# Reworked start-up of the fused decoder layer: low-half split of the first K weights, chunked weight reload, interleaved input projection, early activation-table load

A Trainium2 kernel in raw Bass, reviewed for correctness before it was run.

## The reference

~~~python
import numpy as np
import jax
import jax.numpy as jnp
def _softmax(x, axis=-1):
    return jax.nn.softmax(x, axis=axis)
def _gelu(x):
    return jax.nn.gelu(x, approximate=True)
def _silu(x):
    return jax.nn.silu(x)
def _sigmoid(x):
    return jax.nn.sigmoid(x)
def _layernorm(x, axis=-1, eps=1e-05):
    m = jnp.mean(x, axis=axis, keepdims=True)
    v = jnp.var(x, axis=axis, keepdims=True)
    return (x - m) / jnp.sqrt(v + eps)
def _scatter_add(tgt, idx, src, axis=0):
    return tgt.at[idx].add(src)
def _segment_sum(src, seg, n):
    return jax.ops.segment_sum(src, seg, n)
kernel_name = 'mk_decoder_preln_d1_seqx_r8_d7a0a1'
def setup_inputs(seed: int=0):
    np.random.seed(seed)
    _w = jnp.asarray
    def _rec_inputs():
        import jax
        import jax.numpy as jnp
        _rk = jax.random.key(seed)
        x = 7.22e-05 + 1 * jax.random.normal(jax.random.fold_in(_rk, 1), (8, 128, 512), jnp.float32)
        _lenS = 128 - jax.random.randint(jax.random.fold_in(_rk, 7), (8,), 0, max(1, 128 // 4) + 1, jnp.int32)
        _lenS2 = 128 - jax.random.randint(jax.random.fold_in(_rk, 8), (8,), 0, max(1, 128 // 4) + 1, jnp.int32)
        _ctx_4096P = jax.random.normal(jax.random.fold_in(_rk, 11), (8, 16, 512), jnp.float32)
        _ctx_4096c = jax.random.dirichlet(jax.random.fold_in(_rk, 511), 0.3 * jnp.ones((16,), jnp.float32), (8, 128))
        _ctx_4096t = jnp.einsum('bsk,bkd->bsd', _ctx_4096c, _ctx_4096P)
        _ctx_4096t = _ctx_4096t * jax.lax.rsqrt(jnp.mean(jnp.square(_ctx_4096t)) + 1e-12) * 0.953939
        ctx_4096 = 4.13588e-05 + 0.999923 * (_ctx_4096t + 0.3 * jax.random.normal(jax.random.fold_in(_rk, 611), (8, 128, 512), jnp.float32))
        _validS = jnp.arange(128)[None, :] < _lenS[:, None]
        _validS2 = jnp.arange(128)[None, :] < _lenS2[:, None]
        _causal = jnp.tril(jnp.ones((128, 128), dtype=bool))
        mask_BxSxS2_bk0 = jnp.logical_not(jnp.broadcast_to(_validS2[:, None, :], (8, 128, 128)))
        return (x, ctx_4096, mask_BxSxS2_bk0)
    x, ctx_4096, mask_BxSxS2_bk0 = _rec_inputs()
    def _L0_attn_setup():
        import jax, jax.numpy as jnp
        import numpy as np
        import math
        D_MODEL = 256
        D_STATE = 16
        EXPAND = 2
        D_INNER = D_MODEL * EXPAND
        DT_RANK = math.ceil(D_MODEL / 16)
        BATCH, SEQ_LEN = (2, 64)
        key = jax.random.key(seed)
        ks = jax.random.split(key, 6)
        x = jax.random.normal(ks[0], (BATCH, SEQ_LEN, D_INNER), dtype=jnp.float32)
        A_log = jnp.log(jax.random.uniform(ks[1], (D_INNER, D_STATE), minval=0.5, maxval=16.0, dtype=jnp.float32))
        D = jnp.ones((D_INNER,), dtype=jnp.float32)
        x_proj_w = 0.02 * jax.random.normal(ks[2], (DT_RANK + 2 * D_STATE, D_INNER), dtype=jnp.float32)
        dt_init_std = DT_RANK ** (-0.5)
        dt_proj_w = jax.random.uniform(ks[3], (D_INNER, DT_RANK), minval=-dt_init_std, maxval=dt_init_std, dtype=jnp.float32)
        dt = jnp.exp(jax.random.uniform(ks[4], (D_INNER,), dtype=jnp.float32) * (math.log(0.1) - math.log(0.001)) + math.log(0.001))
        dt = jnp.clip(dt, 0.0001, None)
        dt_proj_b = dt + jnp.log(-jnp.expm1(-dt))
        return {'x': x, 'A_log': A_log, 'D': D, 'x_proj_w': x_proj_w, 'dt_proj_w': dt_proj_w, 'dt_proj_b': dt_proj_b}
    _L0_attn_all = _L0_attn_setup()
    _L0_attn_in = {k: v for k, v in _L0_attn_all.items() if k in ('A_log', 'D', 'x_proj_w', 'dt_proj_w', 'dt_proj_b')}
    del _L0_attn_all
    def _L0_xattn_setup():
        import jax, jax.numpy as jnp
        import numpy as np
        B, LQ, LK, D, H, DH = (2, 128, 128, 512, 32, 128)
        EPS = 1e-05
        def _rmsnorm(x, weight):
            var = jnp.mean(jnp.square(x), axis=-1, keepdims=True)
            return x * jax.lax.rsqrt(var + EPS) * weight
        key = jax.random.key(seed)
        ks = jax.random.split(key, 8)
        scale = 0.02
        return {'hidden_states': jax.random.normal(ks[0], (B, LQ, D), jnp.float32), 'key_value_states': jax.random.normal(ks[1], (B, LK, D), jnp.float32), 'attention_mask': jax.random.randint(ks[2], (B, LQ, LK), 0, 2) > 0, 'position_bias': jax.random.normal(ks[3], (H, LQ, LK), jnp.float32), 'ln_weight': jnp.ones((D,), jnp.float32), 'w_q': jax.random.normal(ks[4], (H * DH, D), jnp.float32) * scale, 'w_k': jax.random.normal(ks[5], (H * DH, D), jnp.float32) * scale, 'w_v': jax.random.normal(ks[6], (H * DH, D), jnp.float32) * scale, 'w_out': jax.random.normal(ks[7], (D, H * DH), jnp.float32) * scale}
    _L0_xattn_all = _L0_xattn_setup()
    _L0_xattn_in = {k: v for k, v in _L0_xattn_all.items() if k in ('position_bias', 'ln_weight', 'w_q', 'w_k', 'w_v', 'w_out')}
    del _L0_xattn_all
    def _L0_ffn_setup():
        import jax, jax.numpy as jnp
        import numpy as np
        B_SZ, S, D_IN, D_OUT = (4, 512, 512, 512)
        E, R = (16, 16)
        key = jax.random.key(seed)
        ks = jax.random.split(key, 6)
        x = jax.random.normal(ks[0], (B_SZ, S, D_IN), dtype=jnp.float32)
        W = jax.random.normal(ks[1], (D_OUT, D_IN), dtype=jnp.float32) * (1.0 / np.sqrt(D_IN))
        b = jax.random.normal(ks[2], (D_OUT,), dtype=jnp.float32) * 0.01
        A = jax.random.normal(ks[3], (E, R, D_IN), dtype=jnp.float32) * (1.0 / np.sqrt(D_IN))
        Bw = jax.random.normal(ks[4], (E, D_OUT, R), dtype=jnp.float32) * (1.0 / np.sqrt(R))
        probs = jax.random.uniform(ks[5], (E,), dtype=jnp.float32)
        probs = probs / jnp.sum(probs)
        return {'x': x, 'W': W, 'b': b, 'A': A, 'B': Bw, 'probs': probs}
    _L0_ffn_all = _L0_ffn_setup()
    _L0_ffn_in = {k: v for k, v in _L0_ffn_all.items() if k in ('W', 'b', 'A', 'B', 'probs')}
    del _L0_ffn_all
    return {'x': x, 'ctx_4096': ctx_4096, 'mask_BxSxS2_bk0': mask_BxSxS2_bk0, 'L0_attn_A_log': _L0_attn_in['A_log'], 'L0_attn_D': _L0_attn_in['D'], 'L0_attn_x_proj_w': _L0_attn_in['x_proj_w'], 'L0_attn_dt_proj_w': _L0_attn_in['dt_proj_w'], 'L0_attn_dt_proj_b': _L0_attn_in['dt_proj_b'], 'L0_xattn_position_bias': _L0_xattn_in['position_bias'], 'L0_xattn_ln_weight': _L0_xattn_in['ln_weight'], 'L0_xattn_w_q': _L0_xattn_in['w_q'], 'L0_xattn_w_k': _L0_xattn_in['w_k'], 'L0_xattn_w_v': _L0_xattn_in['w_v'], 'L0_xattn_w_out': _L0_xattn_in['w_out'], 'L0_ffn_W': _L0_ffn_in['W'], 'L0_ffn_b': _L0_ffn_in['b'], 'L0_ffn_A': _L0_ffn_in['A'], 'L0_ffn_B': _L0_ffn_in['B'], 'L0_ffn_probs': _L0_ffn_in['probs']}
def reference(x, ctx_4096, mask_BxSxS2_bk0, L0_attn_A_log, L0_attn_D, L0_attn_x_proj_w, L0_attn_dt_proj_w, L0_attn_dt_proj_b, L0_xattn_position_bias, L0_xattn_ln_weight, L0_xattn_w_q, L0_xattn_w_k, L0_xattn_w_v, L0_xattn_w_out, L0_ffn_W, L0_ffn_b, L0_ffn_A, L0_ffn_B, L0_ffn_probs):
    import jax
    import jax.numpy as jnp
    def _L0_attn_ref(x, A_log, D, x_proj_w, dt_proj_w, dt_proj_b):
        import jax, jax.numpy as jnp
        import numpy as np
        import math
        D_MODEL = 256
        D_STATE = 16
        EXPAND = 2
        D_INNER = D_MODEL * EXPAND
        DT_RANK = math.ceil(D_MODEL / 16)
        BATCH, SEQ_LEN = (2, 64)
        A = -jnp.exp(A_log)
        xp = jnp.einsum('bld,rd->blr', x, x_proj_w)
        dt_in = xp[..., :DT_RANK]
        B = xp[..., DT_RANK:DT_RANK + D_STATE]
        C = xp[..., DT_RANK + D_STATE:]
        dt = jax.nn.softplus(jnp.einsum('blr,dr->bld', dt_in, dt_proj_w) + dt_proj_b)
        dA = jnp.exp(dt[..., None] * A)
        dBx = dt[..., None] * B[:, :, None, :] * x[..., None]
        def step(h, inp):
            dA_t, dBx_t, C_t = inp
            h = dA_t * h + dBx_t
            y = jnp.einsum('bdn,bn->bd', h, C_t)
            return (h, y)
        h0 = jnp.zeros((x.shape[0], D_INNER, D_STATE), dtype=x.dtype)
        _, ys = jax.lax.scan(step, h0, (jnp.moveaxis(dA, 1, 0), jnp.moveaxis(dBx, 1, 0), jnp.moveaxis(C, 1, 0)))
        y = jnp.moveaxis(ys, 0, 1) + D * x
        return y
    def _L0_xattn_ref(hidden_states, key_value_states, attention_mask, position_bias, ln_weight, w_q, w_k, w_v, w_out):
        import jax, jax.numpy as jnp
        import numpy as np
        B, LQ, LK, D, H, DH = (2, 128, 128, 512, 32, 128)
        EPS = 1e-05
        def _rmsnorm(x, weight):
            var = jnp.mean(jnp.square(x), axis=-1, keepdims=True)
            return x * jax.lax.rsqrt(var + EPS) * weight
        x = _rmsnorm(hidden_states, ln_weight)
        b, lq, _ = x.shape
        lk = key_value_states.shape[1]
        h_q = (x @ w_q.T).reshape(b, lq, H, DH)
        h_k = (key_value_states @ w_k.T).reshape(b, lk, H, DH)
        h_v = (key_value_states @ w_v.T).reshape(b, lk, H, DH)
        score = jnp.einsum('bqhd,bkhd->bhqk', h_q, h_k)
        score = score + position_bias[None]
        m = attention_mask[:, None]
        score = jnp.where(m, score, -jnp.inf)
        score = jax.nn.softmax(score, axis=-1)
        score = jnp.where(m, score, 0.0)
        attn = jnp.einsum('bhqk,bkhd->bqhd', score, h_v).reshape(b, lq, H * DH)
        out = attn @ w_out.T
        return hidden_states + out
    def _L0_ffn_ref(x, W, b, A, B, probs):
        import jax, jax.numpy as jnp
        import numpy as np
        B_SZ, S, D_IN, D_OUT = (4, 512, 512, 512)
        E, R = (16, 16)
        out = jnp.einsum('bsd,od->bso', x, W) + b
        h = jnp.einsum('bsd,erd->bser', x, A)
        contrib = jnp.einsum('bser,e,eor->bso', h, probs, B)
        return out + contrib
    x = x + _L0_attn_ref(_layernorm(x, axis=-1), L0_attn_A_log, L0_attn_D, L0_attn_x_proj_w, L0_attn_dt_proj_w, L0_attn_dt_proj_b)
    x = x + _L0_xattn_ref(_layernorm(x, axis=-1), ctx_4096, mask_BxSxS2_bk0, L0_xattn_position_bias, L0_xattn_ln_weight, L0_xattn_w_q, L0_xattn_w_k, L0_xattn_w_v, L0_xattn_w_out)
    x = x + _L0_ffn_ref(_layernorm(x, axis=-1), L0_ffn_W, L0_ffn_b, L0_ffn_A, L0_ffn_B, L0_ffn_probs)
    return x
_drawn_inputs = setup_inputs
def setup_inputs(seed=0):
    import zlib
    import numpy as np
    out = dict(_drawn_inputs(seed))
    spreads = {'L0_attn_D': (1.0, 0.2), 'L0_xattn_ln_weight': (1.0, 0.6)}
    factors = {'L0_attn_A_log': 5.424,
     'L0_attn_x_proj_w': 2.738,
     'L0_attn_dt_proj_w': 8.0,
     'L0_attn_dt_proj_b': 3.828,
     'L0_ffn_b': 29.916,
     'L0_ffn_probs': 3.138}
    for name, (base, spread) in spreads.items():
        noise = np.random.default_rng([zlib.crc32(name.encode()), seed]).standard_normal(out[name].shape)
        drawn = base * np.exp(spread * noise) if base else spread * noise
        out[name] = jnp.asarray(drawn.astype(out[name].dtype))
    for name, factor in factors.items():
        out[name] = (out[name] * factor).astype(out[name].dtype)
    return out
~~~

## The kernel before

This version passed the check below.

Parts that the change does not touch are left out, as marked.

~~~python
from contextlib import ExitStack
import concourse.bass as bass
from concourse import mybir
F32 = mybir.dt.float32
F32R = mybir.dt.float32r
BF16 = mybir.dt.bfloat16
U8 = mybir.dt.uint8
ALU = mybir.AluOpType
ACT = mybir.ActivationFunctionType
AX_X = mybir.AxisListType.X
P = 128
B = 8
S = 128
D = 512
C = D // P
T = B * S
H = 32
N = 16
R = 16
RX = R + 2 * N
G = 4
NG = H // G
HB = B // 2
HT = HB * S
KP = 2 * G
V_LN2 = 4
K_LN2 = 2
WARM = 24
KZ = 5
STEPS = 2 * H
TRI = 3
SCANS = N // TRI
REST = N - TRI * SCANS
J = TRI * C
E = 16
ER = E * 16 // P
EPS = 1e-5
MASKED = -1e30
def decoder_layer(nc, a):
    k_dram = nc.dram_tensor("k_scratch", (STEPS, P, HT), F32, kind="Internal").ap()
    v_dram = nc.dram_tensor("v_scratch", (STEPS, P, HT), F32, kind="Internal").ap()
    xp_dram = nc.dram_tensor("xp_scratch", (2, N, T), F32, kind="Internal").ap()
    v_dram_g = v_dram.rearrange("(q h) p x -> q p h x", h=G)
    with ExitStack() as whole:
        def sb(stack, name, shape, dt=F32, side="left"):
            return stack.enter_context(nc.sbuf_tensor(name, shape, dt, side=side))
        acc = whole.enter_context(nc.psum_tensor("acc", [P, 4, 512], F32))
        misc = whole.enter_context(nc.psum_tensor("misc", [P, 4, 512], F32))
# ... lines 49 to 80 left out
        with ExitStack() as scan:
# ... lines 82 to 89 left out
            dtb = sb(scan, "dtb", [P, C])
            xpw = sb(scan, "xpw", [P, C, RX])
            dtw = sb(scan, "dtw", [R, D])
            maskraw = sb(scan, "maskraw", [P, B, S], U8)
# ... lines 94 to 101 left out
        wo_lo = [sb(whole, f"wo_lo{i}", [P, D], F32R) for i in pair]
        k_sb = [sb(whole, f"k_sb{i}", [P, HT]) for i in pair]
        v_sb = [sb(whole, f"v_sb{i}", [P, HB, P]) for i in pair]
        q_sb = [sb(whole, f"q_sb{i}", [P, HT]) for i in pair]
        prob = [sb(whole, f"prob{i}", [P, HB, S]) for i in pair]
        pt_sb = [sb(whole, f"pt_sb{i}", [P, HB, S]) for i in pair]
        bias = [sb(whole, f"bias{i}", [P, S]) for i in pair]
        bm = [sb(whole, f"bm{i}", [P, HB, S]) for i in pair]
        negm = [sb(whole, f"negm{i}", [P, HB]) for i in pair]
        psum = [sb(whole, f"psum{i}", [P, HB]) for i in pair]
        rec = [sb(whole, f"rec{i}", [P, HB]) for i in pair]
        ot_hi = [sb(whole, f"ot_hi{i}", [P, HT], F32R) for i in pair]
        ot_lo = [sb(whole, f"ot_lo{i}", [P, HT], F32R) for i in pair]
        w_tok = w[:, :, :].rearrange("p c (h d) -> p (c h) d", d=D)
        xp_sb = base[:, 0:2, :].rearrange("p h t -> p (h t)")
        ctx_raw = base[:, :, :].rearrange("p (c h) t -> p c (h t)", c=C)
        def sem(name):
            return whole.enter_context(nc.semaphore(name))
        x_in = [sem(f"x_in{i}") for i in range(2)]
        ctx_in = [sem(f"ctx_in{i}") for i in range(C)]
        params_in, x_again, wraw_in = sem("params_in"), sem("x_again"), sem("wraw_in")
        k_stored = [sem(f"k_stored{i}") for i in range(2)]
        v_stored = [sem(f"v_stored{i}") for i in range(2)]
        xp_stored = sem("xp_stored")
        bc_in = [sem(f"bc_in{i}") for i in range(TRI)]
        wq_in = [sem(f"wq_in{i}") for i in pair]
        wo_in = [sem(f"wo_in{i}") for i in pair]
        kb_in = [sem(f"kb_in{i}") for i in pair]
        v_in = [sem(f"v_in{i}") for i in pair]
        ffn_in, out_stored = sem("ffn_in"), sem("out_stored")
        ident_set, ident_done, mask_done = sem("ident_set"), sem("ident_done"), sem("mask_done")
        ctx_hi_done, ctx_lo_done = sem("ctx_hi_done"), sem("ctx_lo_done")
        w_hi_done, w_lo_done = sem("w_hi_done"), sem("w_lo_done")
        k_done, k_evac, v_done, v_evac = sem("k_done"), sem("k_evac"), sem("v_done"), sem("v_evac")
        ln_var, ln_log, ln_exp = sem("ln_var"), sem("ln_log"), sem("ln_exp")
        ln1_done = sem("ln1_done")
        xt_ps, xt_evac, xp_ps, xp_evac, dt_ps = sem("xt_ps"), sem("xt_evac"), sem("xp_ps"), sem("xp_evac"), sem("dt_ps")
        sp_max, sp_abs, sp_exp = sem("sp_max"), sem("sp_abs"), sem("sp_exp")
        sp_log, sp_v, sp_done, u_done = sem("sp_log"), sem("sp_v"), sem("sp_done"), sem("u_done")
        a_exp, a_neg = sem("a_exp"), sem("a_neg")
        y_ready, da_free, da_ready = sem("y_ready"), sem("da_free"), sem("da_ready")
        dbx_done, prod_done = sem("dbx_done"), sem("prod_done")
        yt_ps, x1_done, zn_done, zt_ps = sem("yt_ps"), sem("x1_done"), sem("zn_done"), sem("zt_ps")
        z_hi_done, z_lo_done = sem("z_hi_done"), sem("z_lo_done")
        wq_hi_done, wq_lo_done = sem("wq_hi_done"), sem("wq_lo_done")
        wo_hi_done, wo_lo_done = sem("wo_hi_done"), sem("wo_lo_done")
        q_done, q_evac, s_done, sb_done = sem("q_done"), sem("q_evac"), sem("s_done"), sem("sb_done")
        bm_done = sem("bm_done")
        mx_done, exp_done, rec_done, recv_done = sem("mx_done"), sem("exp_done"), sem("rec_done"), sem("recv_done")
        p_ready, t_done, pt_evac, pv_done = sem("p_ready"), sem("t_done"), sem("pt_evac"), sem("pv_done")
        ot_hi_done, ot_lo_done, o_done, x2_done = sem("ot_hi_done"), sem("ot_lo_done"), sem("o_done"), sem("x2_done")
# ... lines 153 to 179 left out
        def _(sp):
            for c in range(C):
                sp.dma_start(wraw[:, c], a["wk"][0][:, c]).then_inc(ctx_in[c], 16)
                sp.dma_start(ctx_raw[:, c], a["ctxT"][:, c]).then_inc(ctx_in[c], 16)
            for i in range(2):
                sp.dma_start(w_tok[:, HB * i:HB * (i + 1)],
                             a["x"][HB * i:HB * (i + 1)].rearrange("b t d -> t b d")).then_inc(x_in[i], 16)
            for dst, src in ((negA, "A_log"), (dskip, "D"), (dtb, "dt_b"), (xpw, "xp_w"), (dtw, "dt_w"), (lnw, "ln_w")):
                sp.dma_start(dst[:], a[src]).then_inc(params_in, 16)
            sp.dma_start(maskraw[:], a["mask"].rearrange("b q k -> q b k")).then_inc(params_in, 16)
            def k_store(g, j):
                sp.wait_ge(k_evac, KP * g + j + 1)
                sp.dma_start(k_dram[H * (j % 2) + G * g + j // 2], kst[j % 2][:]).then_inc(k_stored[j % 2], 16)
            def v_store(g, q):
                sp.wait_ge(v_evac, B * g + 2 * q + 2)
                sp.dma_start(v_dram_g[NG * (q // 2) + g, :, :, 2 * P * (q % 2):2 * P * (q % 2 + 1)],
                             vst[q % 2][:, :, :, :].rearrange("p h b d -> p h (b d)")).then_inc(v_stored[q % 2], 16)
            def load_w(w_of_group, c):
                sp.dma_start(wraw[:, c], w_of_group[:, c]).then_inc(wraw_in, 16)
            def k_group(g, more, start=3):
                for j in range(KP):
                    k_store(g, j)
                    if more and start <= j < start + C:
                        if j == start:
                            sp.wait_ge(w_lo_done, 2 * g + 1)
                        load_w(a["wk"][g + 1], j - start)
            def v_group(g, more):
                for q in range(4):
                    v_store(g, q)
                    if more and 1 <= q < 3:
                        if q == 1:
                            sp.wait_ge(w_lo_done, 2 * g + 2)
                        for c in range(2 * (q - 1), 2 * q):
                            load_w(a["wv"][g + 1], c)
            sp.wait_ge(ctx_lo_done, C)
            for c in range(C):
                load_w(a["wv"][0], c)
            k_group(0, True, KP - C)
            v_group(0, True)
            sp.wait_ge(dt_ps, C)
            sp.wait_ge(xp_stored, 16)
            sp.dma_start(base[:], a["x"].rearrange("b t d -> t b d")).then_inc(x_again, 16)
            with sp.Fori(1, SCANS + 1) as g:
                k_group(g, True)
                v_group(g, True)
            def load_wq(h, p):
                sp.dma_start(wq_raw[p][:], a["wq"][h]).then_inc(wq_in[p], 16)
            def load_kb(g, h, p):
                sp.dma_start(k_sb[p][:], k_dram[g]).then_inc(kb_in[p], 16)
                sp.dma_start(bias[p][:], a["pbias"][h]).then_inc(kb_in[p], 16)
            k_group(NG - 2, True)
            sp.wait_ge(prod_done, C * N)
            for g in range(2):
                load_wq(g, g)
            v_group(NG - 2, True)
            k_group(NG - 1, False)
            v_store(NG - 1, 0)
            for i in range(2):
                sp.wait_ge(k_stored[i], 16 * KP // 2 * NG)
            sp.wait_ge(v_stored[1], 16 * 2 * (NG - 1))
            sp.wait_ge(v_stored[0], 16 * 2 * (NG - 1) + 16)
# ... lines 241 to 283 left out
        def _(pe):
# ... lines 285 to 288 left out
            def k_part(j, bank, c):
                hd, half = slice(j // 2 * P, (j // 2 + 1) * P), slice(j % 2 * HT, (j % 2 + 1) * HT)
                return three(acc[:, bank], wk_hi[:, c, hd], wk_lo[:, c, hd], ctx_hi[:, c, half], ctx_lo[:, c, half],
                             c == 0, c == C - 1)
            def k_sum(g, j):
                pe.wait_ge(k_evac, KP * g + j - 1)
                for c in range(C):
                    mm = k_part(j, j % 2, c)
                mm.then_inc(k_done, 1)
            def v_sum(g, b, first=False):
                if not first or b >= 2:
                    pe.wait_ge(v_evac, B * g + b - 1)
                tok = slice(b * S, (b + 1) * S)
                for c in range(C):
                    mm = three(acc[:, 2 + b % 2], ctx_hi[:, c, tok], ctx_lo[:, c, tok], wv_hi[:, c], wv_lo[:, c],
                               c == 0, c == C - 1)
                mm.then_inc(v_done, 1)
            pe.wait_ge(ident_done, 1)
            for i in range(WARM):
                pe.transpose(misc[:, i % 4, 0:P], ident[:], ident[:])
            for c in range(C):
                pe.wait_ge(ctx_hi_done, c + 1)
                for j in range(4):
                    w_part, m_part = slice(j // 2 * P, (j // 2 + 1) * P), slice(j % 2 * HT, (j % 2 + 1) * HT)
                    pe.matmul(acc[:, j], wk_hi[:, c, w_part], ctx_hi[:, c, m_part], start=(c == 0), stop=False)
                pe.wait_ge(ctx_lo_done, c + 1)
                for j in range(4):
                    w_part, m_part = slice(j // 2 * P, (j // 2 + 1) * P), slice(j % 2 * HT, (j % 2 + 1) * HT)
                    pe.matmul(acc[:, j], wk_hi[:, c, w_part], ctx_lo[:, c, m_part], start=False, stop=False)
                    mm = pe.matmul(acc[:, j], wk_lo[:, c, w_part], ctx_hi[:, c, m_part], start=False, stop=(c == C - 1))
                    if c == C - 1:
                        mm.then_inc(k_done, 1)
            def k_sum_0(j):
                pe.wait_ge(k_evac, j - 3 if j < 6 else j - 1)
                for c in range(C):
                    mm = k_part(j, j % 2, c)
                mm.then_inc(k_done, 1)
            def dt_proj(c):
                if c >= 2:
                    pe.wait_ge(sp_abs, c - 1)
                for half in range(2):
                    mm = pe.matmul(misc[:, 2 * (c % 2) + half], dtw[:, c * P:(c + 1) * P],
                                   xp_sb[0:R, half * HT:(half + 1) * HT], start=True, stop=True)
                mm.then_inc(dt_ps, 1)
            def x_chunk(c):
                if c >= 2:
                    pe.wait_ge(xt_evac, c - 1)
                for b in range(B):
                    if c == 0:
                        pe.wait_ge(ln1_done, b + 1)
                    mm = pe.transpose(misc[:, 2 * (c % 2) + b // HB, b % HB * S:(b % HB + 1) * S],
                                      w_tok[:, b, c * P:(c + 1) * P], ident[:])
                mm.then_inc(xt_ps, 1)
            k_sum_0(4)
            k_sum_0(5)
            x_chunk(0)
            x_chunk(1)
            k_sum_0(6)
            x_chunk(2)
            x_chunk(3)
            k_sum_0(7)
            pe.wait_ge(params_in, 16 * 7)
            pe.wait_ge(xt_evac, C)
            for half in range(2):
                for c in range(C):
                    mm = pe.matmul(misc[0:RX, half], xpw[:, c], y[:, c, half * HT:(half + 1) * HT],
                                   start=(c == 0), stop=(c == C - 1))
            mm.then_inc(xp_ps, 1)
            pe.wait_ge(w_lo_done, 1)
            v_sum(0, 0, True)
            pe.wait_ge(xp_evac, 1)
            for c in range(2):
                dt_proj(c)
            v_sum(0, 1, True)
            for c in range(2, C):
                dt_proj(c)
            for b in range(2, B):
                v_sum(0, b, True)
            def k_group(g, js):
                pe.wait_ge(w_lo_done, 2 * g)
                for j in js:
                    k_sum(g, j)
            def v_group(g, bs=range(B)):
                pe.wait_ge(w_lo_done, 2 * g + 1)
                for b in bs:
                    v_sum(g, b)
            with pe.Fori(1, SCANS + 1) as g:
                k_group(g, range(KP))
                v_group(g)
            k_group(NG - 2, range(KP))
            pe.wait_ge(y_ready, C * N + C)
            for b in range(B):
                if b >= 4:
                    pe.wait_ge(x1_done, b - 3)
                for c in range(C):
                    mm = pe.transpose(misc[:, b % 4, c * P:(c + 1) * P], y[:, c, b * S:(b + 1) * S], ident[:])
                mm.then_inc(yt_ps, 1)
            v_group(NG - 2)
            k_group(NG - 1, range(KZ))
            for c in range(C):
                if c >= 2:
                    pe.wait_ge(z_lo_done, c - 1)
                for b in range(B):
                    if c == 0:
                        pe.wait_ge(zn_done, b + 1)
                    mm = pe.transpose(misc[:, 2 * (c % 2) + b // HB, b % HB * S:(b % HB + 1) * S],
                                      w_tok[:, b, c * P:(c + 1) * P], ident[:])
                mm.then_inc(zt_ps, 1)
                if KZ + c < KP:
                    k_sum(NG - 1, KZ + c)
                else:
                    v_group(NG - 1, [KZ + c - KP])
            v_group(NG - 1, range(KZ + C - KP, 2))
            pe.wait_ge(z_lo_done, C)
            def weff_sum_of(c):
# ... lines 404 to 420 left out
            def step(g, par, half):
# ... lines 422 to 453 left out
                if runs(g - 3):
                    h = (g - 3) % H if known(g) else 1
                    q = 1 - p
                    if known(g) and g == 3:
                        pe.wait_ge(k_evac, KP * NG)
                        pe.wait_ge(v_evac, B * NG)
                    pe.wait_ge(ot_lo_done, g - 2)
# ... lines 461 to 496 left out
        def _(act):
            def inverse_root(n, part):
                act.wait_ge(ln_var, n)
                act.activation(tmp8[:, part], var[:, part], ACT.Ln).then_inc(ln_log, 1)
                act.wait_ge(ln_log, n)
                act.activation(rstd[:, part], tmp8[:, part], ACT.Exp, scale=-0.5).then_inc(ln_exp, 1)
            def split_w(m, hi):
                act.wait_ge(wraw_in, 16 * C * m)
                act.activation(hi[:], wraw[:], ACT.Copy).then_inc(w_hi_done, 1)
            def k_copy(g, j, first=False):
                act.wait_ge(k_done, KP * g + j + 1)
                if not first or j >= 2:
                    act.wait_ge(k_stored[j % 2], 16 * (KP // 2 * g + j // 2))
                bank = j if first and j < 4 else j % 2
                act.activation(kst[j % 2][:], acc[:, bank], ACT.Copy).then_inc(k_evac, 1)
            def v_copy(g, b, first=False):
                act.wait_ge(v_done, B * g + b + 1)
# ... lines 514 to 516 left out
                act.activation(vst[q % 2][:, :, b % 2], acc[:, 2 + b % 2].rearrange("p (h d) -> p h d", d=P),
                               ACT.Copy).then_inc(v_evac, 1)
            def dA_exp(g, t, c):
                act.wait_ge(da_free, J * (g - 1) + C * t + c + 1)
# ... lines 521 to 524 left out
            def group(g, states, bc_loads, v_before, between):
                steps = [(t, c) for t in range(states) for c in range(C)]
                copies = [(k_copy, j) for j in range(KP)] + [(v_copy, b) for b in range(B)]
                for i, (copy, j) in enumerate(copies):
                    if i == 1:
                        act.wait_ge(v_done, B * g)
                        split_w(2 * g + 1, wv_hi)
                    if i == KP:
                        act.wait_ge(k_done, KP * g + KP)
                        split_w(2 * g + 2, wk_hi)
                    if i == KP + v_before:
                        between()
                    if i % 4 != 3 and steps:
                        t, c = steps.pop(0)
                        dA_exp(g, t, c)
                        if c == C - 1 and t < bc_loads:
                            load_bc(TRI * (g - 1) + t + 2, (t + 2) % TRI)
                    copy(g, j)
            def nothing():
                pass
            for c in range(C):
                act.wait_ge(ctx_in[c], 32)
                act.activation(wk_hi[:, c], wraw[:, c], ACT.Copy)
                act.activation(ctx_hi[:, c], ctx_raw[:, c], ACT.Copy).then_inc(ctx_hi_done, 1)
            for j in range(2):
                k_copy(0, j, True)
            inverse_root(1, slice(0, B))
            for j in range(2, 5):
                k_copy(0, j, True)
            split_w(1, wv_hi)
            k_copy(0, 5, True)
            def x_copy(c):
                act.wait_ge(xt_ps, c + 1)
                act.activation(y[:, c].rearrange("p (h t) -> p h t", t=HT), misc[:, 2 * (c % 2):2 * (c % 2) + 2],
                               ACT.Copy).then_inc(xt_evac, 1)
            x_copy(0)
            x_copy(1)
            k_copy(0, 6, True)
            x_copy(2)
            x_copy(3)
            k_copy(0, 7, True)
            act.wait_ge(params_in, 16 * 7)
            act.activation(negA[:], negA[:], ACT.Exp).then_inc(a_exp, 1)
            act.wait_ge(a_exp, 1)
            act.activation(negA[:], negA[:], ACT.Copy, scale=-1.0).then_inc(a_neg, 1)
            act.wait_ge(xp_ps, 1)
            act.activation(xp_sb[0:RX, :].rearrange("p (h t) -> p h t", t=HT), misc[0:RX, 0:2], ACT.Copy).then_inc(xp_evac, 1)
            act.wait_ge(xp_evac, 1)
            act.dma_start(xp_dram.rearrange("a n t -> (a n) t"), xp_sb[R:RX, :]).then_inc(xp_stored, 16)
            act.wait_ge(k_done, KP)
            split_w(2, wk_hi)
            v_copy(0, 0, True)
            def softplus_exp(c):
                act.wait_ge(sp_max, c + 1)
                act.activation(w[:, c].rearrange("p (h t) -> p h t", t=HT), misc[:, 2 * (c % 2):2 * (c % 2) + 2], ACT.Abs,
                               bias=dtb[:, c:c + 1]).then_inc(sp_abs, 1)
                act.wait_ge(sp_abs, c + 1)
                act.activation(w[:, c], w[:, c], ACT.Exp, scale=-1.0).then_inc(sp_exp, 1)
            def softplus_log(c):
                act.wait_ge(sp_exp, c + 1)
                act.activation(u[:, c], w[:, c], ACT.Ln, bias=1.0).then_inc(sp_log, 1)
            softplus_exp(0)
            softplus_exp(1)
            v_copy(0, 1, True)
            softplus_exp(2)
            softplus_exp(3)
            softplus_log(0)
            v_copy(0, 2, True)
            softplus_log(1)
            softplus_log(2)
            act.wait_ge(xp_stored, 16)
            for n in range(2):
                load_bc(n, n)
            v_copy(0, 3, True)
            softplus_log(3)
            for b in range(4, B):
                v_copy(0, b, True)
            act.wait_ge(a_neg, 1)
            with act.Fori(1, SCANS) as g:
# ... lines 604 to 609 left out
            for j in range(K_LN2):
                k_copy(g, j)
            inverse_root(3, slice(0, B))
            for j in range(K_LN2, KZ):
                k_copy(g, j)
            def split_wq(g, p):
                act.wait_ge(wq_in[p], in_count(g, p, 16))
                if not known(g) or g > 1:
                    act.wait_ge(q_done, g - 1)
                act.activation(wq_hi[p][:], wq_raw[p][:], ACT.Copy).then_inc(wq_hi_done, 1)
            def split_wo(g, p):
                act.wait_ge(wo_in[p], in_count(g, p, 16))
                if not known(g) or g > 1:
                    act.wait_ge(o_done, g - 1)
                act.activation(wo_hi[p][:], wo_raw[p][:], ACT.Copy).then_inc(wo_hi_done, 1)
            def z_split(c):
                act.wait_ge(zt_ps, c + 1)
# ... lines 627 to 636 left out
            def step(g, par, half):
                p = par % 2
                if runs(g):
                    act.wait_ge(q_done, g + 1)
                    if not known(g) or g > 1:
                        act.wait_ge(s_done, g - 1)
                    act.activation(q_sb[p][:], psQ, ACT.Copy).then_inc(q_evac, 1)
                if runs(g) and runs(g + 1):
                    split_wq(g + 1, 1 - p)
# ... lines 646 to 656 left out
                if runs(g - 2):
                    act.wait_ge(pv_done, g - 1)
                    if not known(g) or g > 3:
                        act.wait_ge(o_done, g - 3)
                    act.activation(ot_hi[p][:], psO, ACT.Copy).then_inc(ot_hi_done, 1)
                if known(g) and g == STEPS - 2:
                    inverse_root(4, slice(0, HB))
                if known(g) and g == STEPS:
                    high_weff(range(2))
            def high_weff(cs):
                for c in cs:
                    act.wait_ge(weff_sum, c + 1)
                    act.activation(weff_hi[:, c], ffn_w[:, c], ACT.Copy).then_inc(weff_hi_done, 1)
            def behind(g):
                if g <= 2:
# ... lines 672 to 675 left out
            for half in range(2):
                bank = acc if half else misc
                for c in range(C):
                    act.wait_ge(zf_ps, C * half + c + 1)
                    act.activation(zf_hi[:, c, half * HT:(half + 1) * HT], bank[:, c], ACT.Copy).then_inc(zf_hi_done, 1)
                if half == 0:
                    inverse_root(5, slice(HB, B))
        @block.vector
        def _(dve):
# ... lines 685 to 688 left out
                dve.wait_ge(dve_chain, links[0])
            def moments(tile, bs):
                for b in bs:
                    last = dve.bn_stats(stats[:, b], tile[:, b])
                link(last)
                for b in bs:
                    last = dve.bn_aggr(mv[:, b], stats[:, b])
                link(last)
            def refine(n, part):
                dve.wait_ge(ln_exp, n)
                link(dve.tensor_tensor(tmp8[:, part], rstd[:, part], rstd[:, part], ALU.mult))
                link(dve.tensor_tensor(tmp8[:, part], tmp8[:, part], var[:, part], ALU.mult))
                link(dve.tensor_scalar(tmp8[:, part], tmp8[:, part], -0.5, 1.5, ALU.mult, ALU.add))
                link(dve.tensor_tensor(rstd[:, part], rstd[:, part], tmp8[:, part], ALU.mult))
            def norm(out, tile, b):
                return dve.tensor_scalar(out, tile, mv[:, b, 0:1], rstd[:, b:b + 1], ALU.subtract, ALU.mult)
            for c in range(C):
                dve.wait_ge(ctx_hi_done, c + 1)
                dve.tensor_tensor(wk_lo[:, c], wraw[:, c], wk_hi[:, c].bitcast(F32), ALU.subtract)
                dve.tensor_tensor(ctx_lo[:, c], ctx_raw[:, c], ctx_hi[:, c].bitcast(F32), ALU.subtract).then_inc(ctx_lo_done, 1)
            everyone = slice(0, B)
            for i in range(2):
                dve.wait_ge(x_in[i], 16)
                moments(w_tok, range(HB * i, HB * (i + 1)))
            dve.tensor_scalar(var[:], mv[:, :, 1], EPS, None, ALU.add).then_inc(ln_var, 1)
            refine(1, everyone)
            for b in range(B):
                norm(w_tok[:, b], w_tok[:, b], b).then_inc(ln1_done, 1)
            dve.wait_ge(params_in, 16 * 7)
            dve.tensor_scalar(maskadd[:], maskraw[:], 1.0, -MASKED, ALU.subtract, ALU.mult).then_inc(mask_done, 1)
            dve.tensor_reduce(anykey[:], maskraw[:], AX_X, ALU.max).then_inc(mask_done, 1)
            def softplus_max(c):
                dve.wait_ge(dt_ps, c + 1)
                dve.tensor_scalar(dt_[:, c].rearrange("p (h t) -> p h t", t=HT), misc[:, 2 * (c % 2):2 * (c % 2) + 2],
                                  dtb[:, c:c + 1], 0.0, ALU.add, ALU.max).then_inc(sp_max, 1)
            def rest_of_one(c):
                e, v = w[:, c], v_tile[c]
                dve.wait_ge(sp_exp, c + 1)
                link(dve.tensor_scalar(v, e, 1.0, -1.0, ALU.add, ALU.add))
                dve.tensor_tensor(v, e, v, ALU.subtract).then_inc(sp_v, 1)
            def softplus_sum(c):
                v = v_tile[c]
# ... lines 731 to 779 left out
            for b in range(B):
                dve.wait_ge(yt_ps, b + 1)
                dve.tensor_tensor(base[:, b], base[:, b], misc[:, b % 4], ALU.add).then_inc(x1_done, 1)
            dve.wait_ge(x1_done, B)
            moments(base, range(B))
# ... lines 785 to 799 left out
            for c in range(C):
                dve.wait_ge(z_hi_done, c + 1)
                dve.scalar_tensor_tensor(z_lo[:, c].rearrange("p (h t) -> p h t", t=HT), misc[:, 2 * (c % 2):2 * (c % 2) + 2],
                                         lnw[:, c:c + 1], z_hi[:, c].bitcast(F32).rearrange("p (h t) -> p h t", t=HT),
                                         ALU.mult, ALU.subtract).then_inc(z_lo_done, 1)
            def step(g, par, half):
                p = par % 2
                if runs(g - 2):
# ... lines 808 to 810 left out
                    dve.wait_ge(rec_done, g - 1)
                    dve.tensor_tensor(rec[p][:], rec[p][:], anykey[:, sh * HB:(sh + 1) * HB], ALU.mult).then_inc(recv_done, 1)
                    dve.wait_ge(recv_done, g - 1)
                    dve.tensor_tensor(prob[p][:], prob[p][:], rec[p][:, :].unsqueeze(2).to_broadcast([P, HB, S]),
# ... lines 815 to 821 left out
                if runs(g - 1):
# ... lines 823 to 828 left out
                    dve.wait_ge(sb_done, g)
                    dve.tensor_reduce(negm[q][:], prob[q][:], AX_X, ALU.max, negate=True).then_inc(mx_done, 1)
                if known(g):
                    if g - 3 == H - 1:
# ... lines 833 to 843 left out
                if runs(g - 2):
                    dve.wait_ge(ot_hi_done, g - 1)
                    dve.tensor_tensor(ot_lo[p][:], psO, ot_hi[p][:].bitcast(F32), ALU.subtract).then_inc(ot_lo_done, 1)
            def add_sums(half):
                dve.wait_ge(o_done, (half + 1) * H)
# ... lines 849 to 853 left out
            def low_weff(cs):
                for c in cs:
                    dve.wait_ge(weff_hi_done, c + 1)
                    dve.tensor_tensor(weff_lo[:, c], ffn_w[:, c], weff_hi[:, c].bitcast(F32), ALU.subtract).then_inc(weff_lo_done, 1)
            def moments_3(half):
                part = slice(half * HB, (half + 1) * HB)
# ... lines 860 to 867 left out
            def f_split(half):
                bank = acc if half else misc
                for c in range(C):
                    dve.wait_ge(zf_hi_done, C * half + c + 1)
                    dve.tensor_tensor(zf_lo[:, c, half * HT:(half + 1) * HT], bank[:, c],
                                      zf_hi[:, c, half * HT:(half + 1) * HT].bitcast(F32), ALU.subtract).then_inc(zf_lo_done, 1)
            def finish(bs):
                for b in bs:
                    dve.wait_ge(bias_added, b + 1)
                    dve.wait_ge(f_done, b + 1)
                    dve.tensor_tensor(base[:, b], base[:, b], misc[:, b % HB], ALU.add).then_inc(out_ready, 1)
            pipeline(dve, step)
            low_weff(range(2, C))
            f_split(0)
            add_sums(1)
            moments_3(1)
            norm_3(range(HB, B))
            finish(range(2))
            f_split(1)
            finish(range(2, B))
        @block.gpsimd
        def _(pool):
            pool.memset(ident[:], 0.0).then_inc(ident_set, 1)
            pool.wait_ge(ident_set, 1)
            pool.affine_select(out=ident[:], in_=ident[:], compare_op=ALU.not_equal, fill=1.0, base=0,
                               pattern=[[-1, P]], channel_multiplier=1).then_inc(ident_done, 1)
            def low_w(m, hi, lo):
                pool.wait_ge(w_hi_done, m)
                pool.tensor_tensor(lo[:], wraw[:], hi[:].bitcast(F32), ALU.subtract).then_inc(w_lo_done, 1)
            def add_y(g, t, c):
                j = J * (g - 1) + C * t + c
                pool.wait_ge(prod_done, j + 1)
                pool.tensor_tensor(y[:, c], y[:, c], w[:, c], ALU.add).then_inc(y_ready, 1)
            def y_start(c):
                pool.wait_ge(u_done, c + 1)
                pool.tensor_scalar(y[:, c], y[:, c], dskip[:, c:c + 1], 1.0, ALU.mult, ALU.mult).then_inc(y_ready, 1)
            low_w(1, wv_hi, wv_lo)
            low_w(2, wk_hi, wk_lo)
            pool.wait_ge(params_in, 16 * 7)
            for c in range(C):
                y_start(c)
            with pool.Fori(1, SCANS + 1) as g:
                low_w(2 * g + 1, wv_hi, wv_lo)
                for i in range(J):
                    if i == J // 2:
                        low_w(2 * g + 2, wk_hi, wk_lo)
                    add_y(g, i // C, i % C)
            low_w(2 * NG - 3, wv_hi, wv_lo)
            for c in range(C * REST):
                add_y(NG - 2, c // C, c % C)
            low_w(2 * NG - 2, wk_hi, wk_lo)
            low_w(2 * NG - 1, wv_hi, wv_lo)
            def low_wq(g, p):
                pool.wait_ge(wq_hi_done, g + 1)
                pool.tensor_tensor(wq_lo[p][:], wq_raw[p][:], wq_hi[p][:].bitcast(F32), ALU.subtract).then_inc(wq_lo_done, 1)
            low_wq(0, 0)
            def step(g, par, half):
# ... lines 925 to 927 left out
                if runs(g):
                    sh = g // H if known(g) else half
                    if known(g) and g == 0:
                        pool.wait_ge(mask_done, 1)
                    pool.wait_ge(kb_in[p], in_count(g, p, 32))
                    if not known(g) or g >= 2:
                        pool.wait_ge(sb_done, g - 1)
                    pool.tensor_tensor(bm[p][:], bias[p][:, :].unsqueeze(1).to_broadcast([P, HB, S]),
                                       maskadd[:, sh * HB:(sh + 1) * HB], ALU.add).then_inc(bm_done, 1)
                if runs(g - 2):
                    pool.wait_ge(wo_hi_done, g - 1)
                    pool.tensor_tensor(wo_lo[p][:], wo_raw[p][:], wo_hi[p][:].bitcast(F32), ALU.subtract).then_inc(wo_lo_done, 1)
            def step_and_tail(g, par, half):
                step(g, par, half)
                if known(g) and g == H:
                    pool.wait_ge(ffn_in, 16 * 6)
                    for e in range(ER):
                        pool.tensor_scalar(eb_sb[:, e], eb_sb[:, e], eprob[:, e:e + 1], 1.0, ALU.mult, ALU.mult).then_inc(eb_done, 1)
                if known(g) and STEPS <= g <= STEPS + 1:
                    add_bias(0, range(2 * (g - STEPS), 2 * (g - STEPS) + 2))
            def add_bias(half, bs):
                pool.wait_ge(ln3_done, (half + 1) * HB)
                for b in bs:
                    b += half * HB
                    pool.tensor_tensor(base[:, b], base[:, b], ffn_b[:], ALU.add).then_inc(bias_added, 1)
            pipeline(pool, step_and_tail)
            add_bias(1, range(HB))
def kernel(**inputs):
# ... lines 956 to 988 left out
    for name, v in arrays.items():
        v = np.ascontiguousarray(v)
        given[f"in_{name}"] = v
        a[name] = nc.dram_tensor(f"in_{name}", v.shape, mybir.dt.from_np(v.dtype), kind="ExternalInput").ap()
    a["out"] = nc.dram_tensor("out_x", x.shape, F32, kind="ExternalOutput").ap()
# ... lines 994 to 997 left out
~~~

## The change

The change shortens the prologue before the scan. The low half of the first K weights moves from VectorE to GpSimd under two new semaphores, so each wraw chunk can be refilled with V weights as soon as its own split is finished. The input projection is accumulated chunk by chunk in misc banks 0 and 1, while the later transposes of normalised x share banks 2 and 3. The projection's evacuation moves ahead of the last K copy, and a small dummy Ln brings the activation table in early.

~~~diff
--- before.py
+++ after.py
@@ -130,8 +130,9 @@
         v_in = [sem(f"v_in{i}") for i in pair]
         ffn_in, out_stored = sem("ffn_in"), sem("out_stored")
         ident_set, ident_done, mask_done = sem("ident_set"), sem("ident_done"), sem("mask_done")
         ctx_hi_done, ctx_lo_done = sem("ctx_hi_done"), sem("ctx_lo_done")
+        wk_hi_0, wk_lo_0 = sem("wk_hi_0"), sem("wk_lo_0")
         w_hi_done, w_lo_done = sem("w_hi_done"), sem("w_lo_done")
         k_done, k_evac, v_done, v_evac = sem("k_done"), sem("k_evac"), sem("v_done"), sem("v_evac")
         ln_var, ln_log, ln_exp = sem("ln_var"), sem("ln_log"), sem("ln_exp")
         ln1_done = sem("ln1_done")
@@ -210,10 +211,10 @@
                         if q == 1:
                             sp.wait_ge(w_lo_done, 2 * g + 2)
                         for c in range(2 * (q - 1), 2 * q):
                             load_w(a["wv"][g + 1], c)
-            sp.wait_ge(ctx_lo_done, C)
             for c in range(C):
+                sp.wait_ge(wk_lo_0, c + 1)
                 load_w(a["wv"][0], c)
             k_group(0, True, KP - C)
             v_group(0, True)
             sp.wait_ge(dt_ps, C)
@@ -311,8 +312,9 @@
                 for j in range(4):
                     w_part, m_part = slice(j // 2 * P, (j // 2 + 1) * P), slice(j % 2 * HT, (j % 2 + 1) * HT)
                     pe.matmul(acc[:, j], wk_hi[:, c, w_part], ctx_hi[:, c, m_part], start=(c == 0), stop=False)
                 pe.wait_ge(ctx_lo_done, c + 1)
+                pe.wait_ge(wk_lo_0, c + 1)
                 for j in range(4):
                     w_part, m_part = slice(j // 2 * P, (j // 2 + 1) * P), slice(j % 2 * HT, (j % 2 + 1) * HT)
                     pe.matmul(acc[:, j], wk_hi[:, c, w_part], ctx_lo[:, c, m_part], start=False, stop=False)
                     mm = pe.matmul(acc[:, j], wk_lo[:, c, w_part], ctx_hi[:, c, m_part], start=False, stop=(c == C - 1))
@@ -331,30 +333,35 @@
                                    xp_sb[0:R, half * HT:(half + 1) * HT], start=True, stop=True)
                 mm.then_inc(dt_ps, 1)
             def x_chunk(c):
                 if c >= 2:
-                    pe.wait_ge(xt_evac, c - 1)
+                    pe.wait_ge(xt_evac, c)
                 for b in range(B):
                     if c == 0:
                         pe.wait_ge(ln1_done, b + 1)
-                    mm = pe.transpose(misc[:, 2 * (c % 2) + b // HB, b % HB * S:(b % HB + 1) * S],
+                    mm = pe.transpose(misc[:, 2 * min(c, 1) + b // HB, b % HB * S:(b % HB + 1) * S],
                                       w_tok[:, b, c * P:(c + 1) * P], ident[:])
                 mm.then_inc(xt_ps, 1)
+            def x_proj(c):
+                pe.wait_ge(xt_evac, c + 1)
+                for half in range(2):
+                    mm = pe.matmul(misc[0:RX, half], xpw[:, c], y[:, c, half * HT:(half + 1) * HT],
+                                   start=(c == 0), stop=(c == C - 1))
+                if c == C - 1:
+                    mm.then_inc(xp_ps, 1)
             k_sum_0(4)
             k_sum_0(5)
             x_chunk(0)
             x_chunk(1)
             k_sum_0(6)
             x_chunk(2)
+            pe.wait_ge(params_in, 16 * 7)
+            x_proj(0)
+            x_proj(1)
             x_chunk(3)
+            x_proj(2)
+            x_proj(3)
             k_sum_0(7)
-            pe.wait_ge(params_in, 16 * 7)
-            pe.wait_ge(xt_evac, C)
-            for half in range(2):
-                for c in range(C):
-                    mm = pe.matmul(misc[0:RX, half], xpw[:, c], y[:, c, half * HT:(half + 1) * HT],
-                                   start=(c == 0), stop=(c == C - 1))
-            mm.then_inc(xp_ps, 1)
             pe.wait_ge(w_lo_done, 1)
             v_sum(0, 0, True)
             pe.wait_ge(xp_evac, 1)
             for c in range(2):
@@ -543,10 +550,12 @@
             def nothing():
                 pass
             for c in range(C):
                 act.wait_ge(ctx_in[c], 32)
-                act.activation(wk_hi[:, c], wraw[:, c], ACT.Copy)
+                act.activation(wk_hi[:, c], wraw[:, c], ACT.Copy).then_inc(wk_hi_0, 1)
                 act.activation(ctx_hi[:, c], ctx_raw[:, c], ACT.Copy).then_inc(ctx_hi_done, 1)
+            act.wait_ge(ident_done, 1)
+            act.activation(anykey[:, 0:1], ident[:, 0:1], ACT.Ln, bias=1.0)
             for j in range(2):
                 k_copy(0, j, True)
             inverse_root(1, slice(0, B))
             for j in range(2, 5):
@@ -554,25 +563,24 @@
             split_w(1, wv_hi)
             k_copy(0, 5, True)
             def x_copy(c):
                 act.wait_ge(xt_ps, c + 1)
-                act.activation(y[:, c].rearrange("p (h t) -> p h t", t=HT), misc[:, 2 * (c % 2):2 * (c % 2) + 2],
+                act.activation(y[:, c].rearrange("p (h t) -> p h t", t=HT), misc[:, 2 * min(c, 1):2 * min(c, 1) + 2],
                                ACT.Copy).then_inc(xt_evac, 1)
             x_copy(0)
             x_copy(1)
             k_copy(0, 6, True)
             x_copy(2)
             x_copy(3)
-            k_copy(0, 7, True)
             act.wait_ge(params_in, 16 * 7)
             act.activation(negA[:], negA[:], ACT.Exp).then_inc(a_exp, 1)
             act.wait_ge(a_exp, 1)
             act.activation(negA[:], negA[:], ACT.Copy, scale=-1.0).then_inc(a_neg, 1)
             act.wait_ge(xp_ps, 1)
             act.activation(xp_sb[0:RX, :].rearrange("p (h t) -> p h t", t=HT), misc[0:RX, 0:2], ACT.Copy).then_inc(xp_evac, 1)
             act.wait_ge(xp_evac, 1)
             act.dma_start(xp_dram.rearrange("a n t -> (a n) t"), xp_sb[R:RX, :]).then_inc(xp_stored, 16)
-            act.wait_ge(k_done, KP)
+            k_copy(0, 7, True)
             split_w(2, wk_hi)
             v_copy(0, 0, True)
             def softplus_exp(c):
                 act.wait_ge(sp_max, c + 1)
@@ -703,9 +711,8 @@
             def norm(out, tile, b):
                 return dve.tensor_scalar(out, tile, mv[:, b, 0:1], rstd[:, b:b + 1], ALU.subtract, ALU.mult)
             for c in range(C):
                 dve.wait_ge(ctx_hi_done, c + 1)
-                dve.tensor_tensor(wk_lo[:, c], wraw[:, c], wk_hi[:, c].bitcast(F32), ALU.subtract)
                 dve.tensor_tensor(ctx_lo[:, c], ctx_raw[:, c], ctx_hi[:, c].bitcast(F32), ALU.subtract).then_inc(ctx_lo_done, 1)
             everyone = slice(0, B)
             for i in range(2):
                 dve.wait_ge(x_in[i], 16)
@@ -890,8 +897,11 @@
             pool.memset(ident[:], 0.0).then_inc(ident_set, 1)
             pool.wait_ge(ident_set, 1)
             pool.affine_select(out=ident[:], in_=ident[:], compare_op=ALU.not_equal, fill=1.0, base=0,
                                pattern=[[-1, P]], channel_multiplier=1).then_inc(ident_done, 1)
+            for c in range(C):
+                pool.wait_ge(wk_hi_0, c + 1)
+                pool.tensor_tensor(wk_lo[:, c], wraw[:, c], wk_hi[:, c].bitcast(F32), ALU.subtract).then_inc(wk_lo_0, 1)
             def low_w(m, hi, lo):
                 pool.wait_ge(w_hi_done, m)
                 pool.tensor_tensor(lo[:], wraw[:], hi[:].bitcast(F32), ALU.subtract).then_inc(w_lo_done, 1)
             def add_y(g, t, c):
~~~

## The check

The check is the build for the chip, then a run in the instruction-level simulator with its race detector on. The run must end, and the outputs must be finite and agree with the reference within bounds. The ways it can end:

A. it passes
B. a data race: two accesses to the same memory (SBUF, PSUM or DRAM) that nothing orders, a PSUM bank conflict among them
C. a semaphore race: a wait that different increments can meet, or an increment or clear that is not ordered with a wait and can change what the wait sees
D. deadlock or hang: instructions wait on each other for ever, whether the build finds the cycle, the simulator stops, or the run times out
E. NaN or inf turns up in an output or on the way
F. wrong values: finite, but they differ from the reference by more than the check allows
G. a read of memory that was never written or still holds another tile's data, or an access out of bounds
H. the build refuses the kernel: no space, an operand or instruction that the hardware rules do not allow, or a check of the builder such as low-precision accumulation
I. the chip stops the program with an error

## The review, before the run

**wraw reuse (most rewritten ordering).**
- `wraw[:, c]` is read by ScalarE for `wk_hi` and by GpSimd for `wk_lo`; the VectorE read is gone.
- GpSimd waits `wk_hi_0, c + 1`, and SP waits `wk_lo_0, c + 1` before `load_w(a["wv"][0], c)`, so both reads precede the overwrite.
- `split_w(1)` waits `wraw_in` 64, which needs all four loads. The next loads wait `w_lo_done` 1, so no later increment can stand in.

**wk_lo and wk_hi.**
- PE now waits both `ctx_lo_done` and `wk_lo_0` at c+1 before reading the low halves.
- `split_w(2, wk_hi)` overwrites `wk_hi`, and the explicit `k_done, KP` wait is gone. `k_copy(0, 7, True)` immediately before it waits `k_done >= 8`, and KP is 8, so nothing is lost.
- `low_w(2)` rewrites `wk_lo` after `w_hi_done` 2, hence after those matmuls.

**Dropped SP wait on `ctx_lo_done`.** `ctx_raw` and `xp_sb` both alias `base`.
- ScalarE writes `xp_sb` after `xp_ps`, which PE raises after waiting `ctx_lo_done` up to C.
- SP reloads `base` after `dt_ps`, which is later still on PE. VectorE's read of `ctx_raw` stays ordered.

**misc banks.**
- Chunk 0 uses banks 0–1; chunks 1, 2 and 3 use banks 2–3.
- `x_chunk(2)` waits `xt_evac` 2, so chunk 1 has been copied out. `x_chunk(3)` waits 3. `x_copy` uses the same `min(c, 1)` index.
- `x_proj(0)` starts in banks 0–1 after `xt_evac` 1.
- ScalarE's reads of chunks 2 and 3 touch only banks 2–3, so they do not collide with the projection.
- `dt_proj(1)` reuses banks 2–3 after `x_proj(3)` has waited `xt_evac` 4. `dt_proj(0)` reuses banks 0–1 after `xp_evac`.

**Accumulation.**
- Each half has its own bank: one start at c=0, one stop at c=3.
- The `x_chunk(3)` transposes between them clear written-bits only in banks 2–3. The Trainium skill's PSUM page limits that clearing to the bank written.
- `xp_ps` is raised by the last matmul of the second half, once.
- `xpw` is guarded by `params_in` 112, which is exactly seven loads.

**Progress.**
- PE needs `xt_evac` 2, then 3, then 4. ScalarE issues `x_copy(0)`, `x_copy(1)`, `k_copy(0, 6)`, `x_copy(2)`, `x_copy(3)`.
- `k_sum_0(6)` needs `k_evac` 5 and comes before `x_chunk(2)`, so `k_copy(0, 6)` can finish.
- ScalarE's `xp_ps` wait needs only `x_copy(3)`, not `k_copy(0, 7)`.
- `k_sum_0(7)` needs `k_evac` 6, and seven copies precede it.
- `k_copy(0, 7)` needs `k_stored[1]` 48, from stores 1, 3 and 5. Store 5 sits behind `w_lo_done` 1, which follows `split_w(1)`, earlier on ScalarE.
- SP's last wk[1] load needs `k_evac` 8. That copy precedes `split_w(2)`, so there is no cycle.

**Dummy Ln (least trusted place).**
- It writes `anykey[:, 0:1]` with no increment of its own, and VectorE later writes all of `anykey`.
- ScalarE then runs `inverse_root(1)`, which raises `ln_exp`. VectorE waits that in `refine(1, everyone)` before `tensor_reduce(anykey[:] ...)`.
- Relying on a later increment of the same engine was already accepted: the old `wk_hi` copy had none of its own and PE read it after `ctx_hi_done`.
- The `ident` read waits `ident_done`. The arguments are 1 or 2, so the result is finite, and it is overwritten anyway. Ln with `bias=1.0` is already used in `softplus_log`.

**Legality and numerics.**
- GpSimd subtracts SBUF operands into `wk_lo` just as `low_w` already does, and touches no PSUM.
- Products are unchanged, and each half still sums its chunks in the same order.
- Two more semaphores leave the visible count under the 256 on the core, of which some are reserved.

Chances: A 90%, B 4%, C 1%, D 2%, E 0.5%, F 1%, G 0.5%, H 0.8%, I 0.2%.

Forecast: A

## The result

The version passed the check.

## Which parts matter

Each of these was run through the same check:

- the change without its part at lines 315 to 335 (from `for j in range(4):`) of the kernel before: failed with a data race ("RaceCondition: Single-core race (core 0) / READ(wk_lo) without proper synchronization with prior op WRITE(wk_lo) which is Pool instruction #8, but this READ is only synchronized with Pool instructions through #7. / Prior Instruction I-4366 :  PL TensorTensor wait:S[wk_hi_0]>=1 out=[dt.float32r@wk_lo_set:[[2048, 128], [1, 512]]] in=[dt.float32@wraw_set:[[2048, 128], [1, 512]], dt.float32@wk_hi_set:[[2048, 128], [1, 512]]] op=AluOpType.subtract  update:S[wk_lo_0]++1")
- the change without its part at lines 339 to 356 (from `mm = pe.transpose(misc[:, 2 * (c % 2) + b // HB, b % HB * S:(b % HB + `) of the kernel before: gave wrong values ("output 0 (8, 128, 512): relative error 1.090e+00 (under 2e-2 is asked for); farthest at (4, 75, 74): 95.95433044433594 for 360.66876220703125")

## Why

**`wk_lo` hand-over from GpSimd to PE.** The write is `pool.tensor_tensor(wk_lo[:, c], wraw[:, c], ...)`, which raises `wk_lo_0`. The reader is `pe.matmul(acc[:, j], wk_lo[:, c, w_part], ...)`, behind the added `pe.wait_ge(wk_lo_0, c + 1)`. Before the change VectorE wrote `wk_lo` just ahead of the instruction that raised `ctx_lo_done`, so one wait served both. After the move, `ctx_lo_done` says nothing about GpSimd.

The first run with a part left out shows this. It stopped with "READ(wk_lo) without proper synchronization with prior op WRITE(wk_lo)". The writer in the message waits "S[wk_hi_0]>=1", which is c = 0 of `pool.wait_ge(wk_hi_0, c + 1)`. The span left out (lines 315 to 335) also covers the change from `c - 1` to `c` in `x_chunk`, so that run does not test the second edit separately.

**Refilling `wraw`.** ScalarE and GpSimd read `wraw[:, c]`. GpSimd's wait on `wk_hi_0` puts its read after ScalarE's, and `sp.wait_ge(wk_lo_0, c + 1)` puts the load after both. Dropping that wait would let new V weights land under the subtraction (not run).

**Transpose banks.** PE writes `misc[:, 2 * min(c, 1) + b // HB, ...]` and ScalarE reads `misc[:, 2 * min(c, 1):2 * min(c, 1) + 2]`, so chunks 1, 2 and 3 share banks 2 and 3 on both sides. The second run put back the old PE part, lines 339 to 356, while ScalarE kept the new index.

- By the old `2 * (c % 2)`, chunk 2 goes to banks 0 and 1.
- `x_copy(2)` reads banks 2 and 3, which still hold chunk 1, so `y[:, 2]` receives chunk 1's data.
- Chunk 3 lands in banks 2 and 3, where it is read.

Every access is still ordered by `xt_ps` and `xt_evac`, so the result was finite and wrong, "relative error 1.090e+00", rather than a race. The same span holds `x_proj` and the new call order. By the code, the old order makes the same sums, so the index mismatch explains the error.

**Reusing banks 2 and 3.** `pe.wait_ge(xt_evac, c)` makes chunk 2 wait for the copy of chunk 1, and chunk 3 for that of chunk 2. With `c - 1`, chunk 2 could be written while `x_copy(1)` still reads. This is argued from the code; it is not run by itself.

**Split accumulation.** `x_proj` keeps one sum open in bank 0 and one in bank 1 across `x_chunk(3)`. Those transposes go to banks 2 and 3, so they cannot clear the open sums' written-bits. `start=(c == 0)` comes once per bank, and `xp_ps` rises once, after the second half's last matmul.

**Progress.** `k_copy(0, 7, True)` now follows the wait on `xp_ps` in ScalarE's order, and `k_sum_0(7)` follows `x_proj(3)` in PE's order. The projection's own waits are `params_in` and `xt_evac`, and the latter is raised by the four `x_copy` calls, all earlier on ScalarE. `k_copy(0, 7)` waits `k_done` 8, so `split_w(2, wk_hi)` still follows the last K matmul of group 0.

**Dummy Ln.** Its write to `anykey[:, 0:1]` precedes `inverse_root(1)`, whose `ln_exp` VectorE awaits before its `tensor_reduce` into `anykey`. The full run passed with it; no run isolates it. Nothing printed shows whether the prologue became shorter.

## On a chip

The pass gives no chip time, and the Trainium skill's GPSIMD page rates two-input elementwise work there at about half VectorE's speed, so the gain from moving the subtraction is open. By the code, the shared `misc` banks are kept apart by semaphores rather than by timing, so a PSUM bank collision there is not expected. No chip run is shown to confirm it.

## The review in hindsight

The forecast was right, and two of its steps are the ones the partial runs bear out. "PE now waits both `ctx_lo_done` and `wk_lo_0` at c+1 before reading the low halves" is the wait whose span, left out, gave the reported race. "`x_copy` uses the same `min(c, 1)` index" is the agreement whose loss gave wrong values.

Its progress check also holds on recounting: `k_copy(0, 7)` needs `k_stored[1]` at 48, from stores 1, 3 and 5, and store 5 follows SP's wait for `w_lo_done` 1.

One real weakness is the ranking. It named the dummy Ln as the place of least trust, yet that place was closed by an ordinary chain through `ln_exp`. The index agreement between PE and ScalarE was checked and found right, but with no word on what a mismatch would do. It is the more dangerous place, because on a mismatch the semaphores still count correctly, and the second run reported wrong values and no race.

## What to carry to other kernels

When work moves to another engine, find every reader of its result, and every later write over its operands or its result, that relied on the old engine's later increment and order it behind the new producer, by a wait on it or by a chain through an engine that has waited; the run without the span holding PE's wait on `wk_lo_0` failed with a race. When a buffer's bank index changes, change it in writer and reader together. A mismatch can leave every access ordered and show only as wrong values, as the second run did. When an accumulation stays open across transposes, check which banks they write: by the skill's PSUM page, on trn2 the clearing of written-bits stays within the bank written.
